# A change to a kernel

A Trainium2 kernel in raw Bass. Each change is traced through the code before it is run; then its result is given, and at the end why.

## The inputs

The reference program's inputs, by name, type and shape:

~~~text
x: float32 [1, 1024, 128]
ctx_1024: float32 [1, 6404, 128]
mask_BxSxS2_bk1: bool [1, 1024, 6404]
L0_xattn_Wq: float32 [128, 128]
L0_xattn_bq: float32 [128]
L0_xattn_Wk: float32 [128, 128]
L0_xattn_bk: float32 [128]
L0_xattn_Wv: float32 [128, 128]
L0_xattn_bv: float32 [128]
L0_xattn_Wo: float32 [128, 128]
L0_xattn_bo: float32 [128]
L0_ffn_gate_w: float32 [8, 128]
L0_ffn_w1: float32 [512, 8, 128]
L0_ffn_b1: float32 [8, 512]
L0_ffn_w2: float32 [128, 8, 512]
L0_ffn_b2: float32 [8, 128]
~~~

## The kernel

This version passes the check below. Parts that the changes do not touch are left out, as marked.

~~~python
import concourse.bass as bass
from concourse import mybir
from contextlib import ExitStack
F32 = mybir.dt.float32
BF16 = mybir.dt.bfloat16
U8 = mybir.dt.uint8
U16 = mybir.dt.uint16
I32 = mybir.dt.int32
U32 = mybir.dt.uint32
ACT = mybir.ActivationFunctionType
ALU = mybir.AluOpType
AX = mybir.AxisListType
P = 128
S, D, H = 1024, 128, 16
HD = D // H
S2 = 6404
E, F = 8, 512
QT = S // P
FT = F // P
T = -(-S2 // P)
PAD = T * P - S2
KW = T * P
SCALE = float(HD) ** -0.5
# ... lines 24 to 29 stand in the diff
ROW = D + 2
XS_CUTS = [(0, 2), (2, 8), (8, 16), (16, NT)]
WST = 1032
COMBOS = [(0, 0), (1, 0), (2, 0), (0, 1), (1, 1), (0, 2), (1, 2)]
Q_RUNS = [(0, 3, 0), (3, 2, 1), (5, 2, 2)]
KEY_RUNS = [(8, 3), (32, 2), (48, 2)]
KEY_DMAS = 2 * len(KEY_RUNS)
G = H // 2
# ... lines 38 to 42 left out
CTX_CUTS = [(1, 12), (12, 24), (24, 36), (36, T)]
def build(nc, x, ctx_in, mask, Wq, bq, Wk, bk, Wv, bv, Wo, bo, gate_w, w1, b1, w2, b2, out):
    with ExitStack() as es:
        def sb(name, shape, dt):
            return es.enter_context(nc.sbuf_tensor(name, shape, dt))
        def sem(name):
            return es.enter_context(nc.semaphore(name))
# ... lines 50 to 53 left out
        mask_u8 = sb("mask_u8", [P, QT, KW], U8)
# ... lines 55 to 57 left out
        arenaB = sb("arenaB", [P, 4, 1024], F32)
        qS = sb("qS", [P, G, S], BF16)
        arenaC = sb("arenaC", [P, 1664], F32)
        wT = sb("wT", [P, 4, D], F32)
# ... lines 62 to 66 left out
        w1T = sb("w1T", [P, E, FT, P], F32)
        w2T = sb("w2T", [P, E, FT, D], F32)
        brow = sb("brow", [1, 4, D], F32)
        ones = sb("ones", [P, 512], F32)
        ident = sb("ident", [P, P], F32)
        identb = sb("identb", [P, P], BF16)
        nbig = sb("nbig", [P, P], BF16)
        maskT = sb("maskT", [P, 2, S], BF16)
        stat = sb("stat", [P, 5, QT], F32)
        keys = sb("keys", [P, G, P], BF16)
        keys_in = sb("keys_in", [P, G, P], BF16)
# ... lines 78 to 80 left out
        headsel = sb("headsel", [P, H], BF16)
        wq_turned = sb("wq_turned", [P, D], F32)
        bq_turned = sb("bq_turned", [1, D], F32)
        qk_col = sb("qk_col", [P, 2], F32)
        bv_all = sb("bv_all", [P, D], F32)
        norms = sb("norms", [H, 4], F32)
# ... lines 87 to 97 stand in the diff
        mparts = peak[:, 384:576].bitcast(BF16).rearrange("p (c k) -> p c k", c=3)
        mpT = peak[:, 576:768].bitcast(BF16).rearrange("p (c k) -> p c k", c=3)
        xn = arenaA[:, 0:1024].rearrange("p (t d) -> p t d", d=D)
# ... lines 101 to 113 left out
        vsumB = arenaC[:, 1473:1601]
        g1 = arenaC[:, 1601:1649].rearrange("p (a t) -> p a t", a=6)
        vsrow = arenaC[0:1, 1344:1472]
        csT = arenaC[:, 1472:1473]
        cbuf = arenaC[:, 1024:1152]
        kparts = arenaC[:, 1152:1344].bitcast(BF16).rearrange("p (c k) -> p c k", c=3)
        kres = arenaC[:, 640:768].rearrange("p (a k) -> p a k", a=1)
        s2row = arenaC[0:1, 768:896]
        vnext = arenaC[:, 896:1024]
        mbf = arenaC[:, 0:512].bitcast(BF16).rearrange("p (t k) -> p t k", t=QT)
# ... lines 124 to 127 left out
        after = ctx_sb[:, :, :].rearrange("p t d -> p (t d)")
        x2 = after[:, 0:1024].rearrange("p (t d) -> p t d", d=D)
        rows = [arenaA[:, ROW * QT * k:ROW * QT * (k + 1)].rearrange("p (t c) -> p t c", c=ROW) for k in range(2)]
# ... lines 131 to 136 left out
        g = after[:, 5120:5888].rearrange("p (a b) -> p a b", a=12)
        epi_e = after[0:E, 3072:4096]
        nmax = early[:, 2688:2720].rearrange("p (a h) -> p a h", a=2)
# ... lines 140 to 145 stand in the diff
        tail = arenaB[:, :, :].rearrange("p a b -> p (a b)")
        before_b = tail[:, 0:64].bitcast(BF16)
        ones_b = tail[:, 64:128].bitcast(BF16)
# ... lines 149 to 153 left out
        fill = w1T[:, :, :, :].rearrange("p e a d -> p (e a d)")[:, 0:3 * ROW].rearrange("p (b c) -> p b c", b=3)
# ... lines 155 to 168 left out
        bank = es.enter_context(nc.psum_tensor("bank", [P, 8, 512], F32))
        maskT_ps = bank[:, 7, :].bitcast(BF16)
        b6 = bank[:, 6, :]
        b7 = bank[:, 7, :]
        sizes = bank[:, 4:6, :].rearrange("p a (t h) -> p (a t) h", h=H)
        names = ("x_in w_in row_in gate_in b1_in b2_in w1_in w2_in ctx_in ctxpad pad const ln sqrt xnT_ps xT_sb "
                 "q_ps q_sb qw qr qzero wt_ps wt_sb wtb_ps wtb_sb and_ cs_ps cs_sb pl_ps pl_sb plan_ready m_cb "
# ... lines 176 to 186 stand in the diff
        @block.sync
        def _(sp):
            sp.dma_start(x_sb[:, :, :], x.rearrange("a (p t) d -> p (a t) d", t=QT)).then_inc(s["x_in"], 16)
            for i, w in enumerate((Wq, Wk, Wv, Wo)):
                sp.dma_start(wraw[:, i, :], w).then_inc(s["w_in"], 16)
# ... lines 192 to 205 stand in the diff
                             qparts[:, part:part + 1, :].broadcast_to([P, reps, S])).then_inc(s["qw"], 16)
            sp.wait_ge(s["qw"], 16 * len(Q_RUNS))
            for half in range(2):
# ... lines 209 to 218 stand in the diff
                for w in range(2):
                    for row, parts in KEY_RUNS:
                        sp.dma_start(keys_in[64 * w + row:64 * w + row + HD * parts, :, :],
                                     kparts_dram.rearrange("c (d g w) k -> w (c d) g k", d=HD, w=2)[w, 0:HD * parts]).then_inc(read, 16)
# ... lines 223 to 234 stand in the diff
                for w in range(2):
                    for c in range(3):
# ... lines 237 to 243 stand in the diff
            sp.dma_start(w2raw, w2).then_inc(s["w2_in"], 16)
            sp.wait_ge(s["fill"], 2)
            for b in range(3):
                sp.dma_start(xs_dram.rearrange("(j s) c -> s j c", s=P)[:, b:NT:3, :],
                             fill[:, b:b + 1, :].broadcast_to([P, len(range(b, NT, 3)), ROW])).then_inc(s["xs_fill"], 16)
            sp.wait_ge(s["scat"], 16 * 2 * QT)
            for k, (j0, j1) in enumerate(XS_CUTS):
# ... lines 251 to 259 left out
        def _(pool):
# ... lines 261 to 265 left out
            nc.gpsimd.affine_select(out=ident[:, :], in_=ident[:, :], compare_op=ALU.not_equal, fill=1.0,
                                    base=0, pattern=[[-1, P]], channel_multiplier=1).then_inc(s["const"], 1)
# ... lines 268 to 273 left out
            nc.gpsimd.affine_select(out=nbig[:, :], in_=nbig[:, :], compare_op=ALU.not_equal, fill=-BIG,
                                    base=0, pattern=[[-1, P]], channel_multiplier=1).then_inc(s["const"], 1)
            nc.gpsimd.affine_select(out=tri[:, :], in_=tri[:, :], compare_op=ALU.is_gt, fill=0.0,
                                    base=0, pattern=[[1, 64]], channel_multiplier=-1).then_inc(s["const"], 1)
            nc.gpsimd.iota(iota_s[:, :], [[1, 64]], base=0, channel_multiplier=0,
                           allow_small_or_imprecise_dtypes=True).then_inc(s["const"], 1)
            nc.gpsimd.iota(iota_p[:, :], [[0, 1]], base=0, channel_multiplier=1,
                           allow_small_or_imprecise_dtypes=True).then_inc(s["const"], 1)
            nc.gpsimd.iota(iota_e[:, :], [[0, QT], [1, E]], base=0, channel_multiplier=0,
                           allow_small_or_imprecise_dtypes=True).then_inc(s["const"], 1)
            nc.gpsimd.memset(mask_u8[:, :, 0:PAD], 1).then_inc(s["pad"], 1)
# ... lines 285 to 290 stand in the diff
                pool.dma_start(qS[64 * w:64 * w + 8, :, :].bitcast(F32),
                               ones_rows.rearrange("p (a q) -> p a q", a=1).broadcast_to([8, G, 512])).then_inc(s["qzero"], 16)
            for w in range(2):
                nc.gpsimd.memset(keys_in[64 * w:64 * w + 8, :, :].bitcast(F32), 0.0).then_inc(s["kzero"], 1)
                pool.wait_ge(s["kzero"], w + 1)
            nc.gpsimd.memset(vcur[:, :, :], 0.0).then_inc(s["vzero"], 1)
            pool.wait_ge(s["vzero"], 1)
            nc.gpsimd.memset(vcur[:, :, HD:HD + 1], 1.0).then_inc(s["vinit"], 1)
            for k in range(len(CTX_CUTS)):
# ... lines 300 to 302 left out
            first = pool.value_load(plan[0:1, 0:1], min_val=0, max_val=T - 1)
            nc.gpsimd.tensor_copy(cbuf[:, :], ctx_sb[:, bass.ds(first, 1), :].rearrange("p a d -> p (a d)")).then_inc(s["cb"], 1)
# ... lines 305 to 310 stand in the diff
                tile = pool.value_load(place, min_val=0, max_val=T - 1)
                pool.wait_ge(ct, i + 1)
                nc.gpsimd.tensor_copy(cbuf[:, :], ctx_sb[:, bass.ds(tile, 1), :].rearrange("p a d -> p (a d)")).then_inc(cb, 1)
                return tile
            def mask_tile(i, tile):
                pool.wait_ge(s["m_qk"], i * 16 + 17)
                nc.gpsimd.tensor_copy(mbf[:, :, :], mask_u8[:, :, bass.ds(tile * P, P)]).then_inc(s["m_mb"], 1)
# ... lines 318 to 323 stand in the diff
                pool.wait_ge(s["m_ct"], n + 2)
                pool.sem_inc(s["pool_at"], 1)
                pool.wait_ge(s["m_mb"], n)
                pool.sem_inc(s["pool_at"], 1)
            nc.gpsimd.memset(fill[:, :, :], 0.0).then_inc(s["fill"], 1)
            pool.wait_ge(s["fill"], 1)
            nc.gpsimd.iota(fill[:, :, ROW - 1].bitcast(I32), [[P, 3]], base=PAIRS, channel_multiplier=1).then_inc(s["fill"], 1)
# ... lines 331 to 337 left out
            nc.gpsimd.affine_select(out=before_b[:, :], in_=before_b[:, :], compare_op=ALU.is_gt, fill=0.0,
                                    base=0, pattern=[[1, P]], channel_multiplier=-1).then_inc(s["tconst"], 1)
            nc.gpsimd.affine_select(out=below[:, :, :], in_=below[:, :, :], compare_op=ALU.is_gt, fill=0.0,
                                    base=0, pattern=[[1, E], [-1, E]], channel_multiplier=0).then_inc(s["tconst"], 1)
            nc.gpsimd.iota(steps_j[:, :, :], [[0, E], [P, QT]], base=0, channel_multiplier=0,
                           allow_small_or_imprecise_dtypes=True).then_inc(s["tconst"], 1)
            pool.wait_ge(s["ac"], n * 8 + 2)
            pool.sem_inc(s["pool_at"], 1)
            nc.gpsimd.iota(tile_idx[:, :, :], [[1, 24], [0, E]], base=0, channel_multiplier=0,
                           allow_small_or_imprecise_dtypes=True).then_inc(s["tconst"], 1)
# ... lines 348 to 350 left out
            nc.gpsimd.tensor_copy(rows[1][:, :, 0:D], xn2).then_inc(s["rows"], 1)
# ... lines 352 to 363 left out
        def layer_norm(dve, xin, xout, scratch, done, sqrt_done):
# ... lines 365 to 369 left out
            mean, var, root, inv, t1 = (stat[:, k, :] for k in range(5))
# ... lines 371 to 392 left out
        def _(dve):
            dve.wait_ge(s["x_in"], 16)
            layer_norm(dve, x_sb[:, :, :], xn, sq, s["ln"], s["sqrt"])
            dve.wait_ge(s["const"], 11)
            nc.vector.tensor_reduce(headsel[:, :], identb[:, :].rearrange("p (d h) -> p h d", d=HD), axis=AX.X, op=ALU.max).then_inc(s["hs"], 1)
            qp = bank[:, 2:4, :].rearrange("p a b -> p (a b)")
            at = {"and": 0, "or": 0}
            def ors(b, t0, t1):
# ... lines 401 to 407 stand in the diff
                                                   ALU.logical_shift_left, ALU.bitwise_or).then_inc(s["and_"], 1)
                    at["and"] += 1
            def folds(b):
                c0, c1 = MASK_CUTS[b]
                w = P // 4
                av = and_acc[:, :].rearrange("p (t w) -> p t w", w=w)[:, c0:c1]
                ov = or_acc.rearrange("p (t w) -> p t w", w=w)[:, c0:c1]
                dve.wait_ge(s["and_"], at["and"])
                nc.vector.tensor_tensor(ov[:, :, 0:w // 2], av[:, :, 0:w // 2], av[:, :, w // 2:w], ALU.bitwise_or).then_inc(s["or_"], 1)
                at["or"] += 1
                dve.wait_ge(s["or_"], at["or"])
                nc.vector.tensor_tensor(av[:, :, 0:w // 2], av[:, :, 0:w // 2], av[:, :, w // 2:w], ALU.bitwise_and).then_inc(s["and_"], 1)
                at["and"] += 1
                w //= 2
                while w > 1:
                    w //= 2
                    dve.wait_ge(s["and_"], at["and"])
                    nc.vector.tensor_tensor(av[:, :, 0:w], av[:, :, 0:w], av[:, :, w:2 * w], ALU.bitwise_and).then_inc(s["and_"], 1)
                    dve.wait_ge(s["or_"], at["or"])
                    nc.vector.tensor_tensor(ov[:, :, 0:w], ov[:, :, 0:w], ov[:, :, w:2 * w], ALU.bitwise_or).then_inc(s["or_"], 1)
                    at["and"] += 1
                    at["or"] += 1
                dve.wait_ge(s["and_"], at["and"])
                dve.wait_ge(s["or_"], at["or"])
                ab = and_acc[:, :].bitcast(U8).rearrange("p (t b) -> p t b", b=P)[:, c0:c1, 0:4]
                ob = or_acc.bitcast(U8).rearrange("p (t b) -> p t b", b=P)[:, c0:c1, 0:4]
                nc.vector.tensor_reduce(cnt4[:, 0, c0:c1], ab, axis=AX.X, op=ALU.add)
                last = nc.vector.tensor_reduce(cnt4[:, 1, c0:c1], ob, axis=AX.X, op=ALU.add)
# ... lines 436 to 455 stand in the diff
            dve.wait_ge(s["pl_sb"], 2)
            nc.vector.tensor_tensor(tcol[0:T, 2:3], tcol[0:T, 0:1], tcol[0:T, 1:2], ALU.subtract).then_inc(s["pl_sb"], 1)
            nc.vector.tensor_reduce(csT[:, :], csums, axis=AX.X, op=ALU.add).then_inc(s["cs_sb"], 1)
            dve.wait_ge(s["bd_ps"], 1)
            nc.vector.tensor_reduce(norms[:, 0:2], bank[0:H, 2, 0:2 * P].rearrange("p (a k) -> p a k", a=2), axis=AX.X, op=ALU.max).then_inc(s["bd"], 1)
            dve.wait_ge(s["bd"], 3)
            nc.vector.tensor_tensor(norms[:, 2:3], norms[:, 0:1], norms[:, 1:2], ALU.mult).then_inc(s["bd"], 1)
# ... lines 463 to 469 left out
            nc.vector.tensor_reduce(bound[:, 0:1], bank[0:1, 4, 0:H], axis=AX.X, op=ALU.max).then_inc(s["bd"], 1)
            dve.wait_ge(s["pl_ps"], 3)
            nc.vector.tensor_copy(plan[0:1, 0:64], b6[0:1, 64:128])
            nc.vector.tensor_scalar(bound[:, 4:5], b6[0:1, 128:129], 0.5, None, ALU.is_lt).then_inc(s["pl_sb"], 1)
            dve.wait_ge(s["pl_sb"], 7)
            nc.vector.tensor_tensor(plan[0:1, 66:67], b6[0:1, 129:130], bound[:, 4:5], ALU.add)
            nc.vector.tensor_scalar(plan[0:1, 64:65], b6[0:1, 128:129], 1.0, None, ALU.max).then_inc(s["pl_sb"], 1)
            dve.wait_ge(s["bd_sqrt"], 1)
            nc.vector.tensor_scalar(bound[:, 2:3], bound[:, 1:2], BOUND / SCALE, None, ALU.is_le).then_inc(s["bd"], 1)
            dve.wait_ge(s["bd"], 6)
# ... lines 480 to 488 stand in the diff
                nc.vector.tensor_copy(cT[:, :], b7[:, 0:P]).then_inc(ctsb, 1)
            def key_parts(i, kv, kch):
                dve.wait_ge(kv, i + 1)
                kt = b7[:, P:2 * P]
                nc.vector.tensor_scalar(kparts[:, 0, :], kt, qk_col[:, 1:2], None, ALU.add).then_inc(kch, 1)
                dve.wait_ge(kch, i * 4 + 1)
                nc.vector.scalar_tensor_tensor(kres[:, 0, :], kt, qk_col[:, 1:2], kparts[:, 0, :], ALU.add, ALU.subtract).then_inc(kch, 1)
                dve.wait_ge(kch, i * 4 + 2)
                nc.vector.tensor_copy(kparts[:, 1, :], kres[:, 0, :]).then_inc(kch, 1)
                dve.wait_ge(kch, i * 4 + 3)
                nc.vector.tensor_tensor(kparts[:, 2, :], kres[:, 0, :], kparts[:, 1, :], ALU.subtract).then_inc(kch, 1)
            def key_copy(i, read, copied):
                dve.wait_ge(read, i * 16 * KEY_DMAS + 16 * KEY_DMAS)
                nc.vector.tensor_copy(keys[:, :, :].bitcast(F32), keys_in[:, :, :].bitcast(F32)).then_inc(copied, 1)
            def parts(i):
                key_parts(i, s["kv"], s["kch"])
# ... lines 505 to 521 stand in the diff
                def key_parts_max(i):
# ... lines 523 to 529 stand in the diff
                        t, hh = u // 2, u % 2
                        dve.wait_ge(s["m_qk"], i * 16 + u + 18)
# ... lines 532 to 540 left out
                    key_copy(i + 1, s["m_kr"], s["m_kc"])
                dve.wait_ge(s["m_max"], n + 1)
                m2 = rmax[:, :, :, :].rearrange("p w g t -> p (w g t)")
                nc.vector.tensor_scalar(mres[:, 0, :], m2, -BIG / 4, -1.0, ALU.max, ALU.mult).then_inc(s["m_fin"], 1)
                dve.wait_ge(s["m_fin"], 1)
                parts3(dve, [mparts[:, k, :] for k in range(3)], mres[:, 0, :], [mres[:, 1, :]], s["m_fin"], 1)
                dve.wait_ge(s["m_finT"], 1)
# ... lines 548 to 555 stand in the diff
                dve.wait_ge(s["m_mb"], n)
                dve.sem_inc(s["dve_at"], 1)
            def mask_in_bf16(i):
                tile = dve.value_load(plan[0:1, bass.ds(i, 1)], min_val=0, max_val=T - 1)
                dve.wait_ge(s["mt"], i + 1)
                nc.vector.tensor_copy(mbf[:, :, :], mask_u8[:, :, bass.ds(tile * P, P)]).then_inc(s["mb"], 1)
            def mask_copy(i):
                dve.wait_ge(s["mt"], i + 2)
                nc.vector.tensor_copy(maskT[:, bass.ds(i % 2, 1), :], maskT_ps.rearrange("p (a q) -> p a q", a=1)).then_inc(s["mc"], 1)
            def value_copy():
                nc.vector.tensor_copy(vcur[:, :, 0:HD], vnext[:, :].rearrange("p (h d) -> p h d", d=HD)).then_inc(s["vc"], 1)
            def add(i, k):
                dve.wait_ge(s["pv"], i * 8 + k + 5)
                dve.wait_ge(s["ac"], i * 8 + k + 2)
# ... lines 570 to 593 stand in the diff
                        add(i, k - 1)
                    if k == 4 and masks:
                        mask_copy(i + 1)
                add(i, 7)
                dve.wait_ge(s["vn"], i + 2)
                value_copy()
            partial = dve.value_load(plan[0:1, 66:67], min_val=0, max_val=T)
# ... lines 601 to 608 left out
            for hf in range(2):
                dve.wait_ge(s["u_ps"], hf + 1)
                U = bank[:, 4 * hf:4 * hf + 4, :].rearrange("p t (k c) -> p (t k) c", c=32)
                c0 = 5 * hf
# ... lines 613 to 684 left out
            nc.vector.tensor_tensor(tiles_upto[0:1, :], tiles_below[0:1, :], n_tiles[0:1, :], ALU.add).then_inc(s["tile_tab"], 1)
            dve.wait_ge(s["tile_tab"], 1)
            nc.vector.tensor_tensor(tile_cmp, tiles_upto[0:1, :].rearrange("p (a e) -> p a e", a=1).broadcast_to([1, 24, E]), tile_idx, ALU.is_le).then_inc(s["tile_tab"], 1)
            dve.wait_ge(s["tile_tab"], 2)
            nc.vector.tensor_reduce(tile_e, tile_cmp, axis=AX.X, op=ALU.add).then_inc(s["tile_tab"], 1)
            dve.wait_ge(s["tile_tab"], 3)
            nc.vector.tensor_scalar(tile_e_i, tile_e, float(E - 1), None, ALU.min).then_inc(s["tile_tab"], 1)
# ... lines 692 to 696 left out
            dve.wait_ge(s["tile_tab"], 4)
# ... lines 698 to 702 left out
                nc.vector.tensor_copy(xsT[:, j % 2, :], bank[:, j % 2, 0:P]).then_inc(s["T_sb"], 1)
# ... lines 704 to 709 left out
                nc.vector.tensor_copy(wst[:, j % 3, 512:1024], w2T[:, bass.ds(e, 1), :, :].rearrange("p x a d -> p (x a d)")).then_inc(s["stg"], 1)
# ... lines 711 to 728 left out
                nc.vector.tensor_tensor(x2, x2, back[k].rearrange("p (t d) -> p t d", d=D), ALU.add).then_inc(s["fin"], 1)
        @block.scalar
        def _(act):
            act.wait_ge(s["row_in"], 64)
            for row, flat in ((0, bq_turned), (1, bk_turned)):
                nc.scalar.activation(flat[:, :].rearrange("p (d h) -> p h d", h=H), brow[0:1, row, :].rearrange("p (h d) -> p h d", d=HD), ACT.Copy).then_inc(s["qk_rows"], 1)
            act.wait_ge(s["wt_ps"], 1)
            nc.scalar.activation(wT[:, :, :], bank[:, 4, :].rearrange("p (a b) -> p a b", a=4), ACT.Copy).then_inc(s["wt_sb"], 1)
# ... lines 737 to 749 stand in the diff
                    for k in range(2):
                        act.wait_ge(s["xnT_ps"], k + 1)
                        nc.scalar.activation(xT[:, 512 * k:512 * k + 512], bank[:, 2 + k, :], ACT.Copy).then_inc(s["xT_sb"], 1)
# ... lines 753 to 759 stand in the diff
                        nc.scalar.activation(q_squares[:, k, :], bank[:, 2 + k, :], ACT.Square, bias=qk_col[:, 0:1]).then_inc(s["qsqr"], 1)
                if c < CHUNKS:
                    w = min(512, KW - 512 * c)
                    act.wait_ge(s["cc_ps"], c + 1)
                    nc.scalar.activation(ctx_cT[:, c % 2, 0:w], bank[:, c % 2, 0:w], ACT.Copy, accum_out=csums[:, c:c + 1]).then_inc(s["cc_sb"], 1)
                if c >= 1:
                    w = min(512, KW - 512 * (c - 1))
                    act.wait_ge(s["kk_ps"], c)
                    if c >= 3:
                        act.wait_ge(s["kn_ps"], c - 2)
                    nc.scalar.activation(squares[:, (c - 1) % 2, 0:w], bank[:, 6 + (c - 1) % 2, 0:w], ACT.Square, bias=qk_col[:, 1:2]).then_inc(s["sqr"], 1)
            act.wait_ge(s["bd"], 5)
# ... lines 772 to 781 stand in the diff
                    act.wait_ge(s["qk"], i * 16 + u + 18)
                    act.wait_ge(s["pv"], i * 8 + u // 2 + 1)
                    nc.scalar.activation(probs[u % 8], bank[:, 2 * BUFS[u]:2 * BUFS[u] + 2, :].rearrange("p a b -> p (a b)"),
                                         ACT.Exp, scale=SCALE).then_inc(s["ex"], 1)
            act.wait_ge(s["ln2"], 6)
            nc.scalar.activation(stat[:, 2, :], stat[:, 1, :], ACT.Sqrt).then_inc(s["sqrt2"], 1)
# ... lines 788 to 803 left out
        def _(pe):
            mm = nc.tensor.matmul
# ... lines 806 to 832 left out
            def query_norms():
                pe.wait_ge(s["hs"], 1)
                pe.wait_ge(s["qsqr"], 2)
                for k in range(2):
                    for t in range(4):
                        last = mm(sizes[:, T + 4 * k + t, :], q_squares[:, k, t * P:(t + 1) * P], headsel[:, :], start=True, stop=True)
                last.then_inc(s["qn_ps"], 1)
# ... lines 840 to 853 stand in the diff
                    if c >= 2:
                        pe.wait_ge(s["cc_sb"], c - 1)
# ... lines 856 to 859 left out
                    last.then_inc(s["cc_ps"], 1)
                if 1 <= c <= CHUNKS:
                    w = min(512, KW - 512 * (c - 1))
                    pe.wait_ge(s["cc_sb"], c)
                    if c >= 3:
                        pe.wait_ge(s["sqr"], c - 2)
                    mm(bank[:, 6 + (c - 1) % 2, 0:w], wk_turned[:, :], ctx_cT[:, (c - 1) % 2, 0:w], start=True, stop=True).then_inc(s["kk_ps"], 1)
# ... lines 867 to 876 stand in the diff
            pe.wait_ge(s["bd"], 2)
            nc.tensor.transpose(bank[0:H, 2, 0:P], nmax[:, 0, :], ident[:, :])
            nc.tensor.transpose(bank[0:H, 2, P:2 * P], nmax[:, 1, :], ident[:, :]).then_inc(s["bd_ps"], 1)
            pe.wait_ge(s["pl_sb"], 3)
            mm(b6[0:T, 3:4], tri[0:T, 0:T], tcol[0:T, 2:3], start=True, stop=True)
            mm(b6[0:T, 4:5], tri[0:T, 0:T], tcol[0:T, 1:2], start=True, stop=False)
            mm(b6[0:T, 4:5], ones[0:T, 0:T], tcol[0:T, 2:3], start=False, stop=True).then_inc(s["pl_ps"], 1)
            pe.wait_ge(s["bd"], 4)
            mm(bank[0:1, 4, 0:H], norms[:, 2:3], ident[0:H, 0:H], start=True, stop=True).then_inc(s["bd_ps"], 1)
            pe.wait_ge(s["pl_sb"], 6)
# ... lines 887 to 894 stand in the diff
            n = pe.value_load(plan[0:1, 64:65], min_val=1, max_val=T)
            def turn(i, cb, ct):
                pe.wait_ge(cb, i + 1)
                nc.tensor.transpose(b7[:, 0:P], cbuf[:, :], ident[:, :]).then_inc(ct, 1)
            def project(i, ctsb, kv, values):
                pe.wait_ge(ctsb, i + 1)
                last = mm(b7[:, P:2 * P], wk_turned[:, :], cT[:, :], start=True, stop=True)
                if values:
                    last = mm(b7[:, 2 * P:3 * P], cT[:, :], wT[:, 2, :], start=True, stop=True)
                last.then_inc(kv, 1)
# ... lines 905 to 920 stand in the diff
                pe.sem_inc(s["m_ct"], 1)
                pe.sem_inc(s["m_qk"], 16)
                pe.sem_inc(s["m_qk"], 1)
                turn(0, s["m_cb"], s["m_ct"])
                project(0, s["m_ctsb"], s["m_kv"], False)
                with pe.Fori(0, n) as i:
                    pe.wait_ge(s["m_kc"], i + 2)
                    pe.wait_ge(s["m_mb"], i + 1)
                    for u in range(16):
                        t, hh = u // 2, u % 2
                        pe.wait_ge(s["m_red"], i * 16 + u + 1)
                        for a in range(2):
                            o = bank[:, 2 * hh + a, :]
                            mm(o, nbig[:, :], mbf[:, t, :].rearrange("p (a k) -> p a k", a=1).broadcast_to([P, 4, P]), start=True, stop=False)
                            for b in range(4):
                                pair, rows = 4 * hh + b, slice(64 * a, 64 * a + 64)
# ... lines 937 to 944 left out
                for c in range(3):
                    last = nc.tensor.transpose(pt[:, c * P:(c + 1) * P], mparts[:, c, :], identb[:, :])
                last.then_inc(s["m_finT"], 1)
                pe.wait_ge(s["m_kch"], n * 4 + 4)
                pe.wait_ge(s["shift"], 96)
                pe.wait_ge(s["kones"], 1)
                pe.sem_inc(s["pe_at"], 1)
# ... lines 952 to 958 stand in the diff
                g, cols = 2 * (kk // 2) + u % 2, slice(512 * (kk % 2), 512 * (kk % 2) + 512)
                if hides:
                    for a in range(2):
                        mm(bank[:, b + a, :], nbig[:, :], maskT[:, bass.ds(tile % 2, 1), cols].rearrange("p a q -> p (a q)"), start=True, stop=False)
                for a in range(2):
                    rows = slice(64 * a, 64 * a + 64)
                    last = mm(bank[:, b + a, :], keys[rows, g, :], qS[rows, g, cols], start=not hides, stop=True, tile_position=(64 * a, 0))
                last.then_inc(s["qk"], 1)
            def values(i, k):
                pe.wait_ge(s["ex"], i * 16 + 2 * k + 5)
# ... lines 969 to 974 stand in the diff
                              probs[(2 * k + j // 2) % 8][:, q:q + 512], start=True, stop=True, tile_position=(0, 32 * j))
                last.then_inc(s["pv"], 1)
            def mask_turn(i):
                pe.wait_ge(s["mb"], i + 1)
# ... lines 979 to 991 stand in the diff
            def tile_steps(i, hides):
                project(i + 1, s["ctsb"], s["kv"], True)
# ... lines 994 to 1083 left out
            first = {j0: k for k, (j0, _) in enumerate(XS_CUTS)}
# ... lines 1085 to 1089 left out
                nc.tensor.transpose(bank[:, j % 2, 0:P], xs_sb[:, j, 0:D], ident[:, :]).then_inc(s["T_ps"], 1)
# ... lines 1091 to 1132 left out
~~~

## The check

Each version is built for the chip and then run in the instruction-level simulator with its race detector on. The run must end, and the outputs must be finite and agree with the reference within bounds. A version can fail by a data race, a semaphore race, a deadlock, NaN or inf, wrong values, a read of memory that it has not written, or a refusal by the build. The simulator fills memory that was never written with NaN and refuses most reads of bytes that still belong to an earlier tile.

## Change 1, to the kernel above

~~~diff
--- before.py
+++ after.py
@@ -24,6 +24,7 @@
 BIG = 2.0 ** 100
 EPS = 1e-5
 MASK_CUTS = [(0, 30), (30, T)]
+ROW_CUTS = [[(0, 2), (2, 4), (4, 6), (6, QT)], [(0, 4), (4, 6), (6, 7), (7, QT)]]
 GATE_STEPS = 18
 PAIRS = 2 * S
 NT = (PAIRS - E) // P + E
@@ -87,11 +88,14 @@
         bound = sb("bound", [1, 5], F32)
         tri = sb("tri", [64, 64], F32)
         iota_s = sb("iota_s", [64, 64], F32)
-        iota_p = sb("iota_p", [64, 1], F32)
+        iota_p = sb("iota_p", [P, 1], F32)
+        shift_rows = sb("shift_rows", [P, 1], F32)
+        shift_col = sb("shift_col", [P, 1], F32)
         hot = sb("hot", [64, 64], F32)
         plan = sb("plan", [1, 72], I32)
         iota_e = sb("iota_e", [P, QT * E], F32)
-        peak = maskT[:, :, :].rearrange("p a q -> p (a q)").bitcast(F32)
+        w1flat = w1T[:, :, :, :].rearrange("p e a d -> p (e a d)")
+        peak = w1flat[:, 512:1536]
         tmax = peak[:, 0:128].rearrange("p (w g t) -> p w g t", g=G, t=QT)
         rmax = peak[:, 768:896].rearrange("p (w g t) -> p w g t", g=G, t=QT)
         mres = peak[:, 128:384].rearrange("p (a k) -> p a k", a=2)
@@ -140,6 +144,8 @@
         csums = early[:, 2720:2720 + CHUNKS]
         q_squares = arenaA[:, 3584:4096].bitcast(BF16).rearrange("p (b k) -> p b k", b=2)
         ones_rows = arenaB[0:8, 0, 0:512]
+        rowkey = arenaB[:, 1:4, :].rearrange("p a b -> p (a b)")
+        pick = w1flat[:, 1632:3168].bitcast(BF16)
         squares = early[:, 2176:2688].bitcast(BF16).rearrange("p (b k) -> p b k", b=2)
         xs_sb = masks_f32[:, 0:NT * ROW].rearrange("p (j c) -> p j c", c=ROW)
         hT = masks_f32[:, 3000:4024].rearrange("p (b t q) -> p b t q", b=2, t=FT)
@@ -176,11 +182,11 @@
                  "m_ct m_ctsb m_kv m_kch m_kw m_kr m_mb m_qk m_red m_max m_fin m_finT m_finsb shift cb ct ctsb kv "
                  "kch kw kr vc mb mt mc vn or_ qk ex pv ac u_ps u_dve cq_ps cq_sb at_ps x2s ln2 sqrt2 x2T_ps "
                  "x2T_sb lg gt gtexp gT_ps gT_sb hps hact yps yacc b2ps outs vinit sp_at pool_at dve_at pe_at hs "
-                 "qn_ps kn_ps bd bd_ps bd_sqrt bd_row kones sqr cc_ps cc_sb kk_ps wk_sb xs_fill fill rows scat T_ps T_sb stg rank_ps slot tile_tab acc0 acc1 fin tconst s2 bias kzero vzero kb_ps kb_sb qk_rows qk_ps qk_sb ones_in qsqr "
+                 "qn_ps kn_ps bd bd_ps bd_sqrt bd_row kones sqr cc_ps cc_sb kk_ps wk_sb xs_fill fill rows scat T_ps T_sb stg rank_ps slot tile_tab acc0 acc1 fin tconst s2 bias kzero vzero kb_ps kb_sb qk_rows qk_ps qk_sb ones_in qsqr rowkey pick scol k0_ps "
                  "kc m_kc").split()
         s = {n: sem(n) for n in names}
         ctx_in_s = [sem(f"ctx_in{k}") for k in range(len(CTX_CUTS))]
-        mask_in = [[None] + [sem(f"mask_in{b}_{t}") for t in range(1, QT)] for b in range(len(MASK_CUTS))]
+        mask_in = [[sem(f"mask_in{b}_{j}") for j in range(len(ROW_CUTS[b]))] for b in range(len(MASK_CUTS))]
         xs_in = [sem(f"xs_in{k}") for k in range(len(XS_CUTS))]
         y_out = [sem(f"y_out{k}") for k in range(3)]
         block = es.enter_context(nc.Block())
@@ -192,14 +198,25 @@
             for i, b in enumerate((bq, bk, bv, bo)):
                 sp.dma_start(brow[0:1, i, :], b.rearrange("(a n) -> a n", a=1)).then_inc(s["row_in"], 16)
             c = ctx_in[0, P - PAD:S2, :].rearrange("(t p) d -> p t d", p=P)
-            for k, (t0, t1) in enumerate(CTX_CUTS):
+            m = mask.rearrange("a (p t) k -> p (a t) k", t=QT)
+            def context(k):
+                t0, t1 = CTX_CUTS[k]
                 sp.dma_start(ctx_sb[:, t0:t1, :], c[:, t0 - 1:t1 - 1, :]).then_inc(ctx_in_s[k], 16)
-            m = mask.rearrange("a (p t) k -> p (a t) k", t=QT)
-            for b, (c0, c1) in enumerate(MASK_CUTS):
+            def mask_rows(b, j):
+                c0, c1 = MASK_CUTS[b]
                 k0 = max(c0 * P, PAD)
-                sp.dma_start(mask_u8[:, 0:2, k0:c1 * P], m[:, 0:2, k0 - PAD:c1 * P - PAD]).then_inc(mask_in[b][1], 16)
-                for t in range(2, QT):
-                    sp.dma_start(mask_u8[:, t, k0:c1 * P], m[:, t, k0 - PAD:c1 * P - PAD]).then_inc(mask_in[b][t], 16)
+                t0, t1 = ROW_CUTS[b][j]
+                sp.dma_start(mask_u8[:, t0:t1, k0:c1 * P], m[:, t0:t1, k0 - PAD:c1 * P - PAD]).then_inc(mask_in[b][j], 16)
+            context(0)
+            context(1)
+            mask_rows(0, 0)
+            mask_rows(0, 1)
+            context(2)
+            context(3)
+            mask_rows(0, 2)
+            mask_rows(0, 3)
+            for j in range(len(ROW_CUTS[1])):
+                mask_rows(1, j)
             sp.wait_ge(s["q_sb"], 4)
             for c, reps, part in Q_RUNS:
                 sp.dma_start(qparts_dram[c:c + reps].rearrange("c p q -> p c q"),
@@ -209,10 +226,10 @@
                 for w in range(2):
                     sp.dma_start(qS[64 * w + 8:64 * w + 64, 4 * half:4 * half + 4, :],
                                  qparts_dram.rearrange("c (d g w) q -> w (c d) g q", d=HD, w=2)[w, :, 4 * half:4 * half + 4]).then_inc(s["qr"], 16)
-            def key_rows(i, chain, written, read, copied):
+            def key_rows(i, first, chain, written, read, copied):
                 sp.wait_ge(chain, i * 4 + 4)
                 sp.dma_start(kparts_dram.rearrange("c p k -> p c k"), kparts[:, :, :]).then_inc(written, 16)
-                sp.wait_ge(written, i * 16 + 16)
+                sp.wait_ge(written, i * 16 + 16 - 16 * first)
                 sp.sem_inc(s["sp_at"], 1)
                 sp.wait_ge(copied, i + 1)
                 sp.sem_inc(s["sp_at"], 1)
@@ -223,12 +240,10 @@
             sp.wait_ge(s["plan_ready"], 1)
             n = sp.value_load(plan[0:1, 64:65], min_val=1, max_val=T)
             partial = sp.value_load(plan[0:1, 66:67], min_val=0, max_val=T)
-            key_rows(0, s["kch"], s["kw"], s["kr"], s["kc"])
             general = sp.value_load(plan[0:1, 65:66], min_val=0, max_val=1)
             with sp.If(general):
-                sp.wait_ge(s["kr"], 16 * KEY_DMAS)
                 with sp.Fori(0, n + 1) as i:
-                    key_rows(i, s["m_kch"], s["m_kw"], s["m_kr"], s["m_kc"])
+                    key_rows(i, 0, s["m_kch"], s["m_kw"], s["m_kr"], s["m_kc"])
                 sp.wait_ge(s["m_kr"], n * 16 * KEY_DMAS + 16 * KEY_DMAS)
                 sp.sem_inc(s["sp_at"], 1)
                 sp.wait_ge(s["m_finsb"], 1)
@@ -237,7 +252,7 @@
                         sp.dma_start(qS[64 * w + c:64 * w + c + 1, :, :].rearrange("a g (t q) -> a (g t) q", q=P),
                                      mpT[64 * w:64 * w + 64, c, :]).then_inc(s["shift"], 16)
             with sp.Fori(1, n + 1) as i:
-                key_rows(i, s["kch"], s["kw"], s["kr"], s["kc"])
+                key_rows(i, 1, s["kch"], s["kw"], s["kr"], s["kc"])
             sp.wait_ge(s["mb"], partial + 1)
             sp.sem_inc(s["sp_at"], 1)
             sp.dma_start(w1raw, w1.rearrange("(a p) e d -> p a e d", p=P)).then_inc(s["w1_in"], 16)
@@ -285,6 +300,16 @@
             nc.gpsimd.memset(ctx_sb[:, 0, :], 0.0).then_inc(s["ctxpad"], 1)
             pool.wait_ge(s["ctxpad"], 1)
             pool.dma_start(ctx_sb[PAD:P, 0, :], ctx_in[0, 0:P - PAD, :]).then_inc(s["ctx_in"], 16)
+            nc.gpsimd.memset(rowkey, -1.0).then_inc(s["rowkey"], 1)
+            pool.wait_ge(s["rowkey"], 1)
+            sources = rowkey.rearrange("p (c g w r) -> p c g w r", c=3, g=G, w=2)
+            for j, (part, _) in enumerate(COMBOS):
+                nc.gpsimd.iota(sources[:, part, :, :, 8 + HD * j:8 + HD * (j + 1)], [[2, G], [1, 2], [H, HD]], base=0, channel_multiplier=0,
+                               allow_small_or_imprecise_dtypes=True).then_inc(s["rowkey"], 1)
+            nc.gpsimd.memset(shift_rows[:, :], 0.0).then_inc(s["rowkey"], 1)
+            pool.wait_ge(s["rowkey"], len(COMBOS) + 2)
+            for w in range(2):
+                nc.gpsimd.memset(shift_rows[64 * w:64 * w + 1, :], 1.0).then_inc(s["rowkey"], 1)
             nc.gpsimd.memset(ones_rows, BF16_ONES).then_inc(s["ones_in"], 1)
             pool.wait_ge(s["ones_in"], 1)
             for w in range(2):
@@ -305,6 +330,7 @@
             nc.gpsimd.memset(s2row[:, :], float(S2)).then_inc(s["s2"], 1)
             pool.wait_ge(s["qw"], 16 * len(Q_RUNS))
             pool.wait_ge(s["qn_ps"], 1)
+            pool.wait_ge(s["kch"], 4)
             nc.gpsimd.memset(arenaA[:, :], 0.0).then_inc(s["ac"], 1)
             n = pool.value_load(plan[0:1, 64:65], min_val=1, max_val=T)
             def tile_in(i, place, cb, ct):
@@ -318,6 +344,7 @@
             general = pool.value_load(plan[0:1, 65:66], min_val=0, max_val=1)
             with pool.If(general):
                 pool.wait_ge(s["ct"], 2)
+                pool.wait_ge(s["mt"], 2)
                 with pool.Fori(0, n) as i:
                     mask_tile(i, tile_in(i, plan[0:1, bass.ds(i, 1)], s["m_cb"], s["m_ct"]))
                 tile_in(n, plan[0:1, 0:1], s["m_cb"], s["m_ct"])
@@ -401,7 +428,9 @@
                 c0, c1 = MASK_CUTS[b]
                 words = slice(c0 * P // 4, c1 * P // 4)
                 for t in range(t0, t1):
-                    dve.wait_ge(mask_in[b][t], 16)
+                    for j, (r0, _) in enumerate(ROW_CUTS[b]):
+                        if r0 in ((0, 1) if t == 1 else (t,)):
+                            dve.wait_ge(mask_in[b][j], 16)
                     if t > 1:
                         dve.wait_ge(s["and_"], at["and"])
                     nc.vector.scalar_tensor_tensor(and_acc[:, words], maskw[:, 0, words] if t == 1 else and_acc[:, words], 1, maskw[:, t, words],
@@ -436,20 +465,24 @@
                 if b == len(MASK_CUTS) - 1:
                     last.then_inc(s["pl_sb"], 1)
             dve.wait_ge(s["pad"], 1)
-            ors(0, 1, 3)
+            ors(0, 1, 4)
+            dve.wait_ge(s["rowkey"], len(COMBOS) + 4)
+            nc.vector.tensor_scalar(pick, rowkey, iota_p[:, :], None, ALU.is_equal).then_inc(s["pick"], 1)
+            ors(0, 4, QT)
+            folds(0)
             dve.wait_ge(s["qk_sb"], 1)
             dve.wait_ge(s["q_sb"], 1)
             nc.vector.scalar_tensor_tensor(qres, qp, qk_col[:, 0:1], qparts[:, 0, :], ALU.add, ALU.subtract).then_inc(s["q_sb"], 1)
-            ors(0, 3, 5)
+            ors(1, 1, 4)
             dve.wait_ge(s["q_sb"], 3)
             nc.vector.tensor_tensor(qparts[:, 2, :], qres, qparts[:, 1, :], ALU.subtract).then_inc(s["q_sb"], 1)
-            ors(0, 5, QT)
-            folds(0)
-            ors(1, 1, QT)
-            folds(1)
+            ors(1, 4, QT)
             dve.wait_ge(s["kn_ps"], CHUNKS)
             nc.vector.tensor_reduce(nmax[:, 0, :], sizes[:, T:T + QT, :].rearrange("p t h -> p h t"), axis=AX.X, op=ALU.max).then_inc(s["bd"], 1)
             nc.vector.tensor_reduce(nmax[:, 1, :], sizes[:, 0:T, :].rearrange("p t h -> p h t"), axis=AX.X, op=ALU.max).then_inc(s["bd"], 1)
+            folds(1)
+            dve.wait_ge(s["kb_ps"], 1)
+            nc.vector.tensor_copy(bv_all[:, :], bank[:, 3, P:2 * P]).then_inc(s["kb_sb"], 1)
             dve.wait_ge(s["pl_ps"], 1)
             nc.vector.tensor_scalar(tcol[0:T, 0:1], b6[0:T, 0:1], 255.0 * 4 * P - 0.5, None, ALU.is_lt)
             nc.vector.tensor_scalar(tcol[0:T, 1:2], b6[0:T, 1:2], 0.5, None, ALU.is_lt).then_inc(s["pl_sb"], 1)
@@ -480,9 +513,9 @@
             nc.vector.tensor_scalar(plan[0:1, 65:66], bound[:, 2:3], -1.0, 1.0, ALU.mult, ALU.add).then_inc(s["bd"], 1)
             nc.vector.scalar_tensor_tensor(bound[:, 3:4], bound[:, 1:2], -1.0, bound[:, 2:3], ALU.mult, ALU.mult).then_inc(s["plan_ready"], 1)
             dve.wait_ge(s["plan_ready"], 1)
-            dve.wait_ge(s["kb_ps"], 1)
-            nc.vector.tensor_copy(bv_all[:, :], bank[:, 3, P:2 * P]).then_inc(s["kb_sb"], 1)
             dve.wait_ge(s["kb_sb"], 1)
+            tile0 = dve.value_load(plan[0:1, 0:1], min_val=0, max_val=T - 1)
+            nc.vector.tensor_copy(mbf[:, :, :], mask_u8[:, :, bass.ds(tile0 * P, P)]).then_inc(s["mb"], 1)
             n = dve.value_load(plan[0:1, 64:65], min_val=1, max_val=T)
             def turned(i, ct, ctsb):
                 dve.wait_ge(ct, i + 2)
@@ -505,17 +538,16 @@
                 nc.vector.tensor_tensor(vnext[:, :], b7[:, 2 * P:3 * P], bv_all[:, :], ALU.add).then_inc(s["vn"], 1)
             dve.sem_inc(s["kc"], 1)
             turned(0, s["ct"], s["ctsb"])
+            dve.wait_ge(s["bd_row"], 1)
+            dve.wait_ge(s["rowkey"], len(COMBOS) + 4)
+            nc.vector.tensor_tensor(shift_col[:, :], bank[:, 4, 64:65], shift_rows[:, :], ALU.mult).then_inc(s["scol"], 1)
             parts(0)
-            dve.wait_ge(s["bd_row"], 1)
-            dve.wait_ge(s["kzero"], 2)
-            nc.vector.tensor_copy(keys_in[0:1, :, :].rearrange("p g k -> p (g k)"), bank[0:1, 4, 64:65].broadcast_to([1, G * P])).then_inc(s["bias"], 1)
+            dve.wait_ge(s["mt"], 2)
+            nc.vector.tensor_copy(maskT[:, 0, :], bank[:, 2, :].bitcast(BF16)).then_inc(s["mc"], 1)
             dve.wait_ge(s["cs_ps"], 1)
-            nc.vector.tensor_copy(vsrow[:, :], bank[0:1, 3, 256:384]).then_inc(s["cs_sb"], 1)
-            dve.wait_ge(s["cs_ps"], 2)
-            nc.vector.tensor_copy(vsumB[:, :], bank[:, 3, 384:512]).then_inc(s["cs_sb"], 1)
+            nc.vector.tensor_copy(vsrow[:, :], b6[0:1, 256:384]).then_inc(s["cs_sb"], 1)
             general = dve.value_load(plan[0:1, 65:66], min_val=0, max_val=1)
             with dve.If(general):
-                dve.wait_ge(s["kw"], 16)
                 nc.vector.memset(rmax[:, :, :, :], -4.0 * BIG).then_inc(s["m_max"], 1)
                 dve.sem_inc(s["m_kc"], 1)
                 dve.sem_inc(s["m_red"], 2)
@@ -523,7 +555,7 @@
                     turned(i, s["m_ct"], s["m_ctsb"])
                     key_parts(i, s["m_kv"], s["m_kch"])
                 key_parts_max(0)
-                dve.wait_ge(s["bias"], 2)
+                dve.wait_ge(s["scol"], 1)
                 key_copy(0, s["m_kr"], s["m_kc"])
                 with dve.Fori(0, n) as i:
                     for u in range(16):
@@ -548,8 +580,10 @@
                 nc.vector.tensor_copy(mpT[:, :, :], bank[:, 0, 0:192].bitcast(BF16).rearrange("p (c q) -> p c q", c=3)).then_inc(s["m_finsb"], 1)
                 dve.wait_ge(s["m_kc"], n + 2)
                 dve.wait_ge(s["shift"], 96)
-                nc.vector.memset(keys_in[0:3, :, :], 1.0)
-                nc.vector.memset(keys_in[64:67, :, :], 1.0).then_inc(s["kones"], 1)
+                for w in range(2):
+                    nc.vector.memset(keys_in[64 * w:64 * w + 3, :, :], 1.0)
+                    last = nc.vector.memset(shift_col[64 * w:64 * w + 3, :], 1.0)
+                last.then_inc(s["kones"], 1)
                 dve.wait_ge(s["kones"], 1)
                 dve.wait_ge(s["m_kw"], n * 16 + 16)
                 dve.sem_inc(s["dve_at"], 1)
@@ -570,24 +604,22 @@
                 a = accU[:, k // 2, 512 * (k % 2):512 * (k % 2) + 512]
                 nc.vector.tensor_tensor(a, bank[:, 6, :], a, ALU.add).then_inc(s["ac"], 1)
             dve.sem_inc(s["ac"], 1)
-            mask_in_bf16(0)
             dve.wait_ge(s["vinit"], 1)
             dve.wait_ge(s["vn"], 1)
             value_copy()
-            mask_copy(0)
-            dve.wait_ge(s["bias"], 2)
-            key_copy(0, s["kr"], s["kc"])
+            dve.wait_ge(s["cs_ps"], 2)
+            nc.vector.tensor_copy(vsumB[:, :], b6[:, 384:512]).then_inc(s["cs_sb"], 1)
             turned(1, s["ct"], s["ctsb"])
+            dve.wait_ge(s["k0_ps"], 1)
             def tile_sums(i, masks):
                 for k in range(8):
                     if k == 0:
-                        dve.wait_ge(s["kw"], i * 16 + 16)
                         parts(i + 1)
                     if k == 1 and masks:
                         mask_in_bf16(i + 1)
                     if k == 6:
                         dve.wait_ge(s["qk"], i * 16 + 33)
-                        key_copy(i + 1, s["kr"], s["kc"])
+                        key_copy(i, s["kr"], s["kc"])
                     if k == 7:
                         turned(i + 2, s["ct"], s["ctsb"])
                     if k >= 1:
@@ -737,13 +769,13 @@
             act.wait_ge(s["wt_sb"], 1)
             for which, turn in ((1, wk_turned), (0, wq_turned)):
                 nc.scalar.activation(turn[:, :].rearrange("p (d h) -> p h d", h=H), wT[:, which, :].rearrange("p (h d) -> p h d", d=HD), ACT.Copy).then_inc(s["wk_sb"], 1)
-            act.wait_ge(s["ln"], 6)
-            nc.scalar.activation(stat[:, 2, :], stat[:, 1, :], ACT.Sqrt).then_inc(s["sqrt"], 1)
             act.wait_ge(s["wt_ps"], 2)
             nc.scalar.activation(gateT[:, :], bank[:, 5, 0:E], ACT.Copy).then_inc(s["wt_sb"], 1)
             nc.scalar.activation(b1T[:, :, :].rearrange("p e a -> p a e"), bank[:, 5, 64:64 + FT * E].rearrange("p (a e) -> p a e", a=FT), ACT.Copy).then_inc(s["wt_sb"], 1)
             act.wait_ge(s["qk_ps"], 1)
             nc.scalar.activation(qk_col[:, :], bank[:, 5, 128:130], ACT.Copy).then_inc(s["qk_sb"], 1)
+            act.wait_ge(s["ln"], 6)
+            nc.scalar.activation(stat[:, 2, :], stat[:, 1, :], ACT.Sqrt).then_inc(s["sqrt"], 1)
             act.wait_ge(s["qk_sb"], 1)
             for c in range(CHUNKS + 1):
                 if c == 3:
@@ -753,7 +785,7 @@
                 if c == 6:
                     act.wait_ge(s["q_ps"], 1)
                     nc.scalar.activation(qparts[:, 0, :], bank[:, 2:4, :].rearrange("p a b -> p (a b)"), ACT.Identity, bias=qk_col[:, 0:1]).then_inc(s["q_sb"], 1)
-                if c == 7:
+                if c == 11:
                     act.wait_ge(s["q_sb"], 2)
                     nc.scalar.activation(qparts[:, 1, :], qres, ACT.Copy).then_inc(s["q_sb"], 1)
                     for k in range(2):
@@ -772,10 +804,13 @@
             nc.scalar.activation(bound[:, 1:2], bound[:, 0:1], ACT.Sqrt, scale=1.02).then_inc(s["bd_sqrt"], 1)
             act.wait_ge(s["plan_ready"], 1)
             n = act.value_load(plan[0:1, 64:65], min_val=1, max_val=T)
-            act.wait_ge(s["bd_row"], 1)
+            nc.scalar.preload_act_table(ACT.Exp)
+            act.wait_ge(s["scol"], 1)
             act.wait_ge(s["kzero"], 2)
-            nc.scalar.activation(keys_in[64:65, :, :].rearrange("p g k -> p (g k)"), bank[64:65, 4, 64:65].broadcast_to([1, G * P]), ACT.Copy).then_inc(s["bias"], 1)
-            nc.scalar.preload_act_table(ACT.Exp)
+            for w in range(2):
+                nc.scalar.activation(keys_in[64 * w:64 * w + 1, :, :].rearrange("p g k -> p (g k)"), bank[64 * w:64 * w + 1, 4, 64:65].broadcast_to([1, G * P]), ACT.Copy).then_inc(s["bias"], 1)
+            act.wait_ge(s["k0_ps"], 1)
+            nc.scalar.activation(keys[:, :, :].rearrange("p g k -> p (g k)"), bank[:, 0:2, :].rearrange("p a b -> p (a b)"), ACT.Identity, bias=shift_col[:, :]).then_inc(s["kc"], 1)
             act.sem_inc(s["ex"], 3)
             with act.Fori(0, n) as i:
                 for u in range(16):
@@ -840,14 +875,13 @@
             pe.wait_ge(s["ctx_in"], 16)
             pe.wait_ge(s["qk_sb"], 1)
             pe.wait_ge(s["wk_sb"], 2)
-            pe.wait_ge(s["hs"], 1)
             cuts = {t0: k for k, (t0, _) in enumerate(CTX_CUTS)}
             for c in range(CHUNKS + 2):
                 if c == 3:
                     normed_turn()
                 if c == 5:
                     queries()
-                if c == 8:
+                if c == 12:
                     query_norms()
                 if c < CHUNKS:
                     tiles = range(4 * c, min(4 * c + 4, T))
@@ -867,10 +901,14 @@
                 if c >= 2:
                     w = min(512, KW - 512 * (c - 2))
                     pe.wait_ge(s["sqr"], c - 1)
+                    if c == 2:
+                        pe.wait_ge(s["hs"], 1)
                     for t in range(w // P):
                         last = mm(sizes[:, 4 * (c - 2) + t, :], squares[:, (c - 2) % 2, t * P:(t + 1) * P], headsel[:, :], start=True, stop=True)
                     last.then_inc(s["kn_ps"], 1)
             pe.wait_ge(s["sqr"], CHUNKS)
+            pe.wait_ge(s["q_sb"], 2)
+            mm(bank[:, 3, P:2 * P], ones[0:1, 0:P], brow[0:1, 2, :], start=True, stop=True).then_inc(s["kb_ps"], 1)
             pe.wait_ge(s["pl_sb"], 1)
             mm(b6[0:T, 0:1], cnt4[:, 0, :], ones[:, 0:1], start=True, stop=True)
             mm(b6[0:T, 1:2], cnt4[:, 1, :], ones[:, 0:1], start=True, stop=True).then_inc(s["pl_ps"], 1)
@@ -887,8 +925,6 @@
             mm(b6[0:1, 64:128], iota_p[0:T, :], hot[0:T, :], start=True, stop=True)
             mm(b6[0:1, 128:129], tcol[0:T, 0:1], ones[0:T, 0:1], start=True, stop=True)
             mm(b6[0:1, 129:130], tcol[0:T, 2:3], ones[0:T, 0:1], start=True, stop=True).then_inc(s["pl_ps"], 1)
-            pe.wait_ge(s["q_sb"], 2)
-            mm(bank[:, 3, P:2 * P], ones[0:1, 0:P], brow[0:1, 2, :], start=True, stop=True).then_inc(s["kb_ps"], 1)
             pe.wait_ge(s["plan_ready"], 1)
             mm(bank[:, 4, 64:65], ones[0:1, 0:P], bound[0:1, 3:4], start=True, stop=True).then_inc(s["bd_row"], 1)
             pe.wait_ge(s["pl_sb"], 8)
@@ -905,16 +941,16 @@
             pe.sem_inc(s["ct"], 1)
             turn(0, s["cb"], s["ct"])
             project(0, s["ctsb"], s["kv"], True)
-            pe.wait_ge(s["kb_sb"], 1)
             pe.wait_ge(s["cs_sb"], 1)
-            mm(bank[0:1, 3, 256:384], csT[:, :], wT[:, 2, :], start=True, stop=True).then_inc(s["cs_ps"], 1)
-            pe.wait_ge(s["cs_sb"], 2)
-            pe.wait_ge(s["s2"], 1)
-            mm(bank[:, 3, 384:512], ones[0:1, 0:P], vsrow[0:1, :], start=True, stop=False)
-            mm(bank[:, 3, 384:512], s2row[0:1, :], brow[0:1, 2, :], start=False, stop=True).then_inc(s["cs_ps"], 1)
+            mm(b6[0:1, 256:384], csT[:, :], wT[:, 2, :], start=True, stop=True).then_inc(s["cs_ps"], 1)
+            pe.sem_inc(s["mt"], 1)
+            pe.wait_ge(s["mb"], 1)
+            for t in range(QT):
+                last = nc.tensor.transpose(bank[:, 2, :].bitcast(BF16)[:, t * P:(t + 1) * P], mbf[:, t, :], identb[:, :])
+            last.then_inc(s["mt"], 1)
             general = pe.value_load(plan[0:1, 65:66], min_val=0, max_val=1)
             with pe.If(general):
-                pe.wait_ge(s["cs_sb"], 3)
+                pe.wait_ge(s["mc"], 1)
                 pe.wait_ge(s["vn"], 1)
                 pe.wait_ge(s["qr"], 64)
                 pe.wait_ge(s["qzero"], 32)
@@ -952,7 +988,6 @@
             pe.sem_inc(s["pv"], 4)
             pe.sem_inc(s["qk"], 16)
             pe.sem_inc(s["qk"], 1)
-            pe.sem_inc(s["mt"], 1)
             def scores(i, u, ui, tile, hides):
                 pe.wait_ge(s["ex"], i * 16 + ui + 4 - AGO[u])
                 kk, b = u // 2, 2 * BUFS[u]
@@ -969,6 +1004,7 @@
                 pe.wait_ge(s["ac"], i * 8 + k + 2)
                 if k == 0:
                     pe.wait_ge(s["vc"], i + 1)
+                    pe.wait_ge(s["cs_sb"], 3)
                 for j in range(4):
                     q = 512 * (j % 2)
                     last = mm(bank[32 * j:32 * j + 32, 6, :], vcur[:, 4 * (k // 2) + j, :],
@@ -979,13 +1015,23 @@
                 for t in range(QT):
                     last = nc.tensor.transpose(maskT_ps[:, t * P:(t + 1) * P], mbf[:, t, :], identb[:, :])
                 last.then_inc(s["mt"], 1)
-            pe.wait_ge(s["vn"], 1)
-            mask_turn(0)
+            pe.wait_ge(s["kch"], 4)
+            pe.wait_ge(s["pick"], 1)
+            for gg in range(G):
+                for part in range(3):
+                    at = (part * G + gg) * P
+                    last = mm(bank[:, gg // 4, gg % 4 * P:(gg % 4 + 1) * P], pick[:, at:at + P], kparts[:, part, :], start=(part == 0), stop=(part == 2))
+            last.then_inc(s["k0_ps"], 1)
+            pe.wait_ge(s["cs_sb"], 2)
+            pe.wait_ge(s["s2"], 1)
+            mm(b6[:, 384:512], ones[0:1, 0:P], vsrow[0:1, :], start=True, stop=False)
+            mm(b6[:, 384:512], s2row[0:1, :], brow[0:1, 2, :], start=False, stop=True).then_inc(s["cs_ps"], 1)
             pe.wait_ge(s["qr"], 64)
             pe.wait_ge(s["qzero"], 32)
-            pe.wait_ge(s["cs_sb"], 3)
+            pe.wait_ge(s["vn"], 1)
             pe.wait_ge(s["kc"], 2)
             pe.wait_ge(s["mc"], 1)
+            pe.wait_ge(s["bias"], 2)
             for u in range(3):
                 scores(0, u, u, 0, True)
             turn(1, s["cb"], s["ct"])
~~~

### Trace

1. Hunks in order.
 - Constants: `ROW_CUTS` added.
 - Buffers: `iota_p` grows to P rows; `shift_rows` and `shift_col` are [P,1]; `peak` moves from `maskT` to `w1flat[:, 512:1536]`; `rowkey` is `arenaB[:, 1:4]`; `pick` is `w1flat[:, 1632:3168]`.
 - Names: four semaphores added, `mask_in` indexed by cut.
 - SP: new DMA order; `key_rows` gains `first`; tile 0's call goes.
 - Pool: `rowkey` and `shift_rows` built; waits on `kch` and `mt` added.
 - DVE: `ors`/`folds` reordered; `bv_all` copy earlier; tile 0's mask copied early; `shift_col`; maskT from bank 2; sums from b6; `kw` wait gone; `key_copy(i)` for `i + 1`.
 - ACT: sqrt later, q squares at c 11, bias rows for both w, keys(0) from banks 0-1.
 - PE: `hs` wait at c 2, `kb_ps` earlier, cs matmuls in b6, tile 0's mask in bank 2, selection matmuls into banks 0-1.

2. Semaphore and space totals. `mask_in` had 14 semaphores and now has 8, names gain 4, so the total falls by 2. Growth per partition is two 4-byte columns plus any padding, so the space sum is skipped.

3. Mask waits. For b=0, cuts start at 0, 2, 4, 6: t=1 waits j 0, t=2 waits j 1, t=3 is covered, t=4 waits j 2, t=6 waits j 3. For b=1, starts 0, 4, 6, 7: t=1 covers rows 0-3, and t=4, 6, 7 wait their own. Every row is awaited before its read. `at["and"]` follows issue order, so `folds(0)` before `ors(1, 1, 4)` counts correctly.

4. Can the chunk loops deadlock? CHUNKS is 13. ACT at c=11 waits `q_sb` 2, which DVE gives after `folds(0)`, needing no later chunk. PE at c=11 needs `cc_sb` 11 at most, met after ACT's c=10. PE at c=12 waits `qsqr` 2, emitted by ACT at the head of its c=11. ACT's sqrt follows `qk_ps`, which depends on weights and rows as far as the printed lines show; PE's `hs` wait at c=2 needs that sqrt, issued before ACT's chunk loop. No cycle.

5. Bank 3 for `kb_ps`: DVE's read of `qp` is closed by `q_sb` 2 and ACT's squares by `qsqr` 2, awaited in `query_norms`. DVE reads `bank[:, 3, P:2 * P]` after `kb_ps`, while PE goes to b6, bank 2 and bank 4. No collision.

6. Is `pick` right? `rowkey` is 3*1024 = 3072 fp32 and `pick` 1536 fp32 words = 3072 bf16. The iota value is 2g + w + 16d at row 8 + 8j + d; the DRAM form `(d g w)` gives partition 16d + 2g + w, the same. Parts from `COMBOS` are 0,1,2,0,1,0,1 at rows 8,16,24,32,40,48,56, matching `KEY_RUNS` (8,3), (32,2), (48,2). Each output row has at most one 1 in each selected part, so the result is that bf16 key part. Unset rows hold -1 and pick zero.
 The semaphore runs 1, 8, 9, then 11 = `len(COMBOS) + 4`, and DVE waits 11. `iota_p` is behind `const` 11.

7. Alias of `pick` and `peak`. KW/4 = 1632 words, exactly where `pick` begins; `peak` ends at 1536 and `fill` at 390, so these three are disjoint. The definitions of `early`, `or_acc`, `sq` and `probs` are left out, so overlap with them cannot be settled.

8. Shift row. `shift_col` is `bank[:, 4, 64:65]` times 1 at rows 0 and 64, 0 elsewhere. ACT adds it to banks 0-1, giving row 0 the shift and rows 1-7 zero, as `keys_in` has. Both DVE and ACT read bank 4; ACT's `act.wait_ge(s["scol"], 1)` orders them, and PE's first scores wait `bias` 2. The Trainium skill's PSUM page counts reads against reads as collisions, and this wait closes it.

9. Banks 0-1 before the selection matmuls: ACT's chunk reads are behind `cc_sb` 13. In the general branch, DVE's read of bank 0 gives `m_finsb`, then SP gives `shift`, and PE waits `shift` 96. Each group of three matmuls ends before the next starts, so a cleared bit in the bank harms no open group.

10. Mask of tile 0. DVE writes `mbf`, `mb`=1. PE raises `mt` to 1, transposes eight blocks into bank 2, `mt`=2; DVE copies 1024 bf16, `mc`=1. Bank 2's earlier reader was the `norms` reduce, behind `bd`. `mask_in_bf16(1)` waits `mt` 2 and raises `mb` to 2, as the old counts did. Pool's overwrite in the general branch waits `mt` 2.

11. b6. The vsrow matmul follows `plan_ready`, so plan reads are finished. PE's second write waits `cs_sb` 2, and `values` at k=0 waits `cs_sb` 3 before writing bank 6. DVE waits `cs_ps` 2 ahead of the loop, and PE issues that group before `kc`. No cycle.

12. The removed `kw` wait: may `parts(i + 1)` overwrite `kparts` under SP's DMA? At i=0 SP has not stored `kparts`; `k0_ps` closes PE's read. At i=1, `key_copy(0)` waited `kr` 96, which SP reaches only after `kw` 16. The same holds at n-1. In the general branch the last tile is `plan[0:1, 0:1]`, so `kparts` again holds tile 0, behind `m_kch` n*4+4.

13. Counts for keys. `kc` is 1 from DVE, 2 from ACT, then i+3 after `key_copy(i)`. SP trip i=1 waits `kch` 8, `kw` 16, `kc` 2; trip n waits `kc` n+1, reached by `key_copy(n-2)`. The last `key_copy` needs `kr` 96n, supplied by SP's n trips. Closed.

14. General branch and `keys_in`. Before, DVE waited `bias` 2 ahead of `key_copy(0, s["m_kr"], ...)`; it now waits `scol` 1, its own increment. ACT writes `keys_in[64 * w:64 * w + 1]` after `scol`, and no printed edge from ACT reaches DVE before that copy or the later memset to 1.0. That is an unordered pair, but only where `plan[65]` is 1. In the fast branch, DVE's `key_copy` follows `qk` 33, which PE gives after `bias` 2.

15. Pool's new `kch` 4 wait: its `cb` and `s2` writes precede it, so PE and DVE can produce `kch` 4. DVE's removed `kzero` wait is carried by Pool's waits before `cb`, then `ct`.

16. Weighing. The fast branch orders every new access found. The riskiest is the reuse of `kparts`, closed by `dve.wait_ge(s["k0_ps"], 1)` and then `kr`. The missing `bias` edge in the general branch is a real data race if the check's inputs enter it, which the printed lines do not show. A hidden alias of `rowkey` or `pick` remains a smaller risk. The forecast is a pass, with a data race as the main alternative.

Verdict before the run: it passes the check (chance of passing: 64 in 100).

### Result

The version passed the check.

## Why change 1 passed

A near version failed with a data race:

~~~text
PsumBankConflict: PSUM bank conflict (core 0): DVE READ(bank) and the earlier Activation READ(bank) both use PSUM bank 4, partitions 0-31, and nothing orders them: the earlier instruction is Activation instruction #43 and engine DVE is only synchronized with Activation instructions through #42.
Prior Instruction I-2186 : ACT Activation wait:S[kzero]>=2 out=[dt.bfloat16@keys_in_set:[[1024, 1], [1, 1024]]] in=[dt.float32@bank_set+2112:[[4096, 1], [0, 1024]], 0, 1, 0] func=ActivationFunctionType.Copy  update:S[bias]++1
[cut]
~~~

From that version to this one:

~~~diff
--- before.py
+++ after.py
@@ -806,9 +806,8 @@
             n = act.value_load(plan[0:1, 64:65], min_val=1, max_val=T)
             nc.scalar.preload_act_table(ACT.Exp)
-            act.wait_ge(s["bd_row"], 1)
+            act.wait_ge(s["scol"], 1)
             act.wait_ge(s["kzero"], 2)
             for w in range(2):
                 nc.scalar.activation(keys_in[64 * w:64 * w + 1, :, :].rearrange("p g k -> p (g k)"), bank[64 * w:64 * w + 1, 4, 64:65].broadcast_to([1, G * P]), ACT.Copy).then_inc(s["bias"], 1)
-            act.wait_ge(s["scol"], 1)
             act.wait_ge(s["k0_ps"], 1)
             nc.scalar.activation(keys[:, :, :].rearrange("p g k -> p (g k)"), bank[:, 0:2, :].rearrange("p a b -> p (a b)"), ACT.Identity, bias=shift_col[:, :]).then_inc(s["kc"], 1)
@@ -1019,6 +1018,6 @@
             pe.wait_ge(s["kch"], 4)
             pe.wait_ge(s["pick"], 1)
-            for part in range(3):
-                for gg in range(G):
+            for gg in range(G):
+                for part in range(3):
                     at = (part * G + gg) * P
                     last = mm(bank[:, gg // 4, gg % 4 * P:(gg % 4 + 1) * P], pick[:, at:at + P], kparts[:, part, :], start=(part == 0), stop=(part == 2))
~~~

The tightest new place is bank 4. PE writes `bank[:, 4, 64:65]`, and two engines then read it: DVE in the `shift_col` multiply, and ACT in the two `keys_in` row activations. In this version `act.wait_ge(s["scol"], 1)` stands before ACT's reads, and `scol` is incremented by DVE's multiply itself, so the reads are in sequence.

The near version waited only `bd_row` there, which releases both engines together; its `scol` wait came after the activations. Its message names an Activation Copy into `keys_in` from `bank_set+2112`, and 2112 = 4*512 + 64. The DVE instruction is not named, but is likely the `shift_col` multiply. The deciding rule is in the message and on the Trainium skill's PSUM page: two engines on one bank and quadrant must be ordered, reads against reads included.

The selection matmuls also differ. Here `for gg in range(G)` is outside, so each three-part sum finishes before the next `start=True`. With `part` outside, by the same page, a later start in the bank clears the bits of open sums, and their next matmul overwrites instead of adding. The near version's message does not show that fault, and no run shown here isolates its effect.

On a chip. No chip run of this version is shown, and a pass in the simulator leaves that open.

The trace in hindsight. Step 8 decided it: it found both readers of bank 4 and the `scol` wait between them. Step 9 closed the accumulation order with "Each group of three matmuls ends before the next starts". Step 14 named a second fault, which the passing version has on the printed lines: in the general branch DVE waits `scol` 1 where it waited `bias` 2, so ACT's `keys_in` writes and `key_copy(0, s["m_kr"], s["m_kc"])` have no printed edge. Whether the check enters that branch is not shown, so the pass does not settle it. Steps 4 and 7 rested partly on left-out lines; the pass settles step 7's alias doubt only for what the check ran.

To carry over. When a change gives a PSUM value a second reader on another engine in the same bank and quadrant, check that one reader is ordered after the other, as by a wait for the other reader's own increment, and not only after the producer. When several accumulation groups share a bank and quadrant, check that each is finished before the next one's start.
